# A change to a kernel

A Trainium2 kernel in raw Bass. Each change is traced through the code before it is run; then its result is given, and at the end why.

## The inputs

The reference program's inputs, by name, type and shape:

~~~text
L0_attn_x: float32 [8, 256, 128]
L0_attn_Wqkv: float32 [128, 384]
L0_attn_bqkv: float32 [384]
L0_attn_Wout: float32 [128, 128]
L0_attn_bout: float32 [128]
L0_attn_omega: float32 [2, 16, 8, 32]
L0_attn_quad_nodes: float32 [2]
L0_attn_quad_weights: float32 [2]
L0_ffn_wqkv: float32 [2, 128, 1536]
L0_ffn_q_scale: float32 [2, 64]
L0_ffn_k_scale: float32 [2, 64]
L0_ffn_wo: float32 [2, 512, 128]
L0_ffn_ln_g: float32 [2, 128]
L0_ffn_ln_b: float32 [2, 128]
L0_ffn_w1: float32 [2, 128, 682]
L0_ffn_b1: float32 [2, 682]
L0_ffn_w2: float32 [2, 341, 128]
L0_ffn_b2: float32 [2, 128]
~~~

## The kernel

This version passes the check below. Parts that the changes do not touch are left out, as marked.

~~~python
from contextlib import ExitStack
import concourse.bass as bass
import numpy as np
from concourse import mybir
P = 128
F32 = mybir.dt.float32
BF16 = mybir.dt.bfloat16
ALU = mybir.AluOpType
ACT = mybir.ActivationFunctionType
AXX = mybir.AxisListType.X
BATCH, SEQ, CH = 8, 256, 128
TILES = BATCH * SEQ // P
UPS = SEQ // P
DEPTH = 2
A_HEADS, A_DIM, A_M, A_R = 16, 8, 32, 2
A_FEAT = A_R * A_M
PAIRS = A_HEADS // 2
GROUPS = 2
GH = A_HEADS // GROUPS
GROWS = GH * A_DIM + GH
CLIP = 20.0
HEADS, DIM, WIN = 8, 64, 64
INNER = HEADS * DIM
HP = HEADS // 2
QK_SCALE = 8.0
KEYS = 2 * WIN
VCOL = DIM + 1
MASKED = -1e30
HID = CH * 4 * 2 // 3
HCH = -(-HID // P)
HLAST = HID - (HCH - 1) * P
EPS = 1e-5
def shape_constants():
    half = np.arange(0, DIM, 2, dtype=np.float32)
# ... lines 35 to 38 left out
    power = (t - SEQ // 2) / np.float32(WIN // 2)
    scale = base[None, :] ** power[:, None]
    cos, sin = np.cos(freqs), np.sin(freqs)
    cos, sin = np.concatenate([cos, cos], 1), np.concatenate([-sin, sin], 1)
    scale = np.concatenate([scale, scale], 1)
# ... lines 44 to 61 left out
def build(nc, x, Wqkv, bqkv, Wout, bout, omega, nodes, weights, wqkv, q_scale, k_scale, wo, ln_g, ln_b,
          w1, b1, w2, b2, c_rot_cos, c_rot_sin, c_masks, c_ident, c_causal, c_owner, c_node, out):
    with ExitStack() as ctx:
        def sb(name, shape, dt=F32):
            return ctx.enter_context(nc.sbuf_tensor(name, shape, dt))
        def sem(name):
            return ctx.enter_context(nc.semaphore(name))
        x1 = sb("x1", [P, TILES, CH])
        xc = sb("xc", [P, TILES, CH])
        ident = sb("ident", [P, P])
# ... lines 72 to 90 left out
        power = sb("power", [P, 4])
# ... lines 92 to 112 left out
        b_wqkv = sb("b_wqkv", [P, 3 * INNER])
        b_wo = sb("b_wo", [P, HP, CH])
        qk_scale = sb("qk_scale", [P, 2, DIM])
        t_cos = sb("t_cos", [P, UPS, 2, DIM])
        t_sin = sb("t_sin", [P, UPS, 2, DIM])
        hT = sb("hT", [P, WIN + SEQ + 1])
        b_x = sb("b_x", [P, CH])
        b_sq = sb("b_sq", [P, 2 * INNER])
        b_ss = sb("b_ss", [P, 2 * HEADS])
        b_rn = sb("b_rn", [P, 2 * HEADS])
        b_qkn = sb("b_qkn", [P, 2 * INNER])
        b_ra = sb("b_ra", [P, 2 * INNER])
        b_rb = sb("b_rb", [P, 2 * INNER])
        b_qT = sb("b_qT", [P, HP, P])
        b_kz = sb("b_kz", [P, HP, 2, WIN + SEQ])
        b_v = sb("b_v", [P, 2, 2, HEADS, VCOL])
        b_mx = sb("b_mx", [P, HEADS])
        b_p = sb("b_p", [P, HEADS, KEYS])
        b_pT = sb("b_pT", [P, HEADS, P])
        b_rs = sb("b_rs", [P, HEADS])
        b_o = sb("b_o", [P, HEADS, DIM])
        b_oT = sb("b_oT", [P, HP, P])
# ... lines 135 to 140 left out
        c_x = sb("c_x", [P, UPS, CH])
# ... lines 142 to 153 left out
        wide = [ctx.enter_context(nc.psum_tensor(f"wide{i}", [P, 1024], F32)) for i in range(3)]
        bank = [ctx.enter_context(nc.psum_tensor(f"bank{i}", [P, 512], F32)) for i in range(2)]
# ... lines 156 to 200 left out
        xc_ready = sem("xc_ready")
        tables_dve = sem("tables_dve")
        tables_ready = sem("tables_ready")
        b_ss_ready = sem("b_ss_ready")
        b_rn_ready = sem("b_rn_ready")
        rot_a = sem("rot_a")
        mx_ready = sem("mx_ready")
        rs_ready = sem("rs_ready")
        bx_ready = sem("bx_ready")
        hT_ps = sem("hT_ps")
        hT_sb = sem("hT_sb")
        qk_ps = sem("qk_ps")
        sq_sb = sem("sq_sb")
        v_ps = sem("v_ps")
        v_sb = sem("v_sb")
        qkn_ready = sem("qkn_ready")
        rot_b = sem("rot_b")
        rot_ready = sem("rot_ready")
        qkT_ps = sem("qkT_ps")
        qT_sb = sem("qT_sb")
        kz_sb = sem("kz_sb")
        s_ps = sem("s_ps")
        p_in = sem("p_in")
        p_exp = sem("p_exp")
        pT_ps = sem("pT_ps")
        pT_sb = sem("pT_sb")
# ... lines 227 to 234 left out
        cx_ready = sem("cx_ready")
# ... lines 236 to 249 left out
        CONST_LOADS = 15
        ATTN_LOADS = 4
        FFN_LOADS = 13
        TABLE_OPS = 3 * UPS
        STEPS_B = TILES
        STEPS_C = BATCH
        block = ctx.enter_context(nc.Block())
        def xt(buf, b, u=0, n=1):
            return buf[:, bass.ds(b * UPS + u, n), :]
        def flat(t):
            return t.rearrange("p a c -> p (a c)")
        def one(buf, b, u):
            return flat(xt(buf, b, u))
# ... lines 263 to 311 left out
        ZEROED = 7
        SET = UPS * GROUPS + 5
        @block.gpsimd
        def _(pool):
            G = nc.gpsimd
# ... lines 317 to 324 left out
            G.memset(b_v[:], 1.0).then_inc(zeroed, 1)
            G.memset(power[:, 0:1], -0.5).then_inc(zeroed, 1)
            G.memset(power[:, 1:2], 0.5).then_inc(zeroed, 1)
            G.memset(power[:, 2:3], EPS).then_inc(zeroed, 1)
            G.memset(power[:, 3:4], 0.0).then_inc(zeroed, 1)
            pool.wait_ge(zeroed, ZEROED + SET)
            def inverse_root(out, x):
                shape = list(out.shape)
                G.tensor_tensor(x, x, power[:, 2:3].broadcast_to(shape), ALU.add)
                pool.drain()
                return G.tensor_tensor(out, x, power[:, 0:1].broadcast_to(shape), ALU.pow)
            def inverse_norm(out, x):
                G.tensor_tensor(out, x, power[:, 0:1].broadcast_to(list(out.shape)), ALU.pow)
                pool.drain()
                return G.tensor_scalar(out, out, 1e12, None, ALU.min)
            pool.wait_ge(root_in, 1)
            G.tensor_tensor(quad_t[:, 4], quad_t[:, 3], power[:, 1:2].broadcast_to([P, A_R]),
                            ALU.pow).then_inc(root_ready, 1)
            def a_rstds(i, g):
                pool.wait_ge(a_var[i], g + 1)
                inverse_root(rstd[:, i], st2[:, i, :, 1]).then_inc(a_rstd[i], 1)
            def a_head_norms(g):
                pool.wait_ge(a_ss_ready, g + 1)
                inverse_norm(a_rn[:], a_ss[:]).then_inc(a_rn_ready, 1)
            def a_step(g, more):
                if more:
                    a_rstds(0, g + 1)
                    a_head_norms(g + 1)
                a_rstds(1, g)
                a_rstds(2, g)
# ... lines 355 to 359 left out
            with pool.Fori(0, DEPTH) as l:
                pool.wait_ge(attn_w_loaded, (l + 1) * (ATTN_LOADS * 16))
                pool.wait_ge(const_loaded, CONST_LOADS * 16)
                pool.wait_ge(xc_ready, l * STEPS_C + 1)
                for u in range(UPS):
                    G.tensor_tensor(t_cos[:, u], rot_cos[:, u], qk_scale[:], ALU.mult).then_inc(tables_ready, 1)
                    for half in range(2):
                        here = slice(half * DIM // 2, (half + 1) * DIM // 2)
                        there = slice((1 - half) * DIM // 2, (2 - half) * DIM // 2)
                        G.tensor_tensor(t_sin[:, u, :, here], rot_sin[:, u, :, here],
                                        qk_scale[:, :, there], ALU.mult).then_inc(tables_ready, 1)
                def taken(b, u):
                    G.tensor_copy(b_x[:], one(xc, b, u)).then_inc(bx_ready, 1)
                def turned(m, u):
                    pool.wait_ge(b_ss_ready, m + 1)
                    inverse_norm(b_rn[:], b_ss[:]).then_inc(b_rn_ready, 1)
                    pool.wait_ge(qkn_ready, m + 1)
                    src = b_qkn[:].rearrange("p (a h b d) -> p a h b d", a=2, h=HEADS, b=2)
                    dst = b_rb[:].rearrange("p (a h b d) -> p a h b d", a=2, h=HEADS, b=2)
                    for half in range(2):
                        sin = t_sin[:, u, :, half * DIM // 2:(half + 1) * DIM // 2]
                        sin = sin.unsqueeze(2).broadcast_to([P, 2, HEADS, DIM // 2])
                        G.tensor_tensor(dst[:, :, :, half, :], src[:, :, :, 1 - half, :], sin,
                                        ALU.mult).then_inc(rot_b, 1)
                m0 = l * STEPS_B
                taken(0, 0)
                pool.wait_ge(tables_ready, (l + 1) * TABLE_OPS)
                turned(m0, 0)
                with pool.Fori(0, BATCH - 1) as b:
                    taken(b, 1)
                    turned(m0 + b * UPS + 1, 1)
                    pool.wait_ge(xc_ready, l * STEPS_C + b + 2)
                    taken(b + 1, 0)
                    turned(m0 + b * UPS + 2, 0)
                taken(BATCH - 1, 1)
                turned(m0 + TILES - 1, 1)
                pool.wait_ge(rot_ready, (l + 1) * STEPS_B)
                def stream_out(b):
                    if isinstance(b, int):
                        ins = G.tensor_tensor(c_x[:], xt(xc, b, 0, UPS),
                                              power[:, 3:4].unsqueeze(2).broadcast_to([P, UPS, CH]), ALU.add)
                    else:
                        ins = G.tensor_copy(c_x[:], xt(xc, b, 0, UPS))
                    ins.then_inc(cx_ready, 1)
                def stream_biased(m):
                    pool.wait_ge(cx_ready, m + 1)
                    G.tensor_tensor(c_xb[:], c_x[:], c_b2[:].unsqueeze(1).broadcast_to([P, UPS, CH]),
                                    ALU.add).then_inc(xb_ready, 1)
                def rstds(m):
                    pool.wait_ge(c_var, m + 1)
                    inverse_root(c_rstd[:], c_st2[:, :, 1]).then_inc(c_rstd_ready, 1)
                m1 = l * STEPS_C
                pool.wait_ge(attn_added, l * STEPS_B + UPS)
                stream_out(0)
                pool.wait_ge(ffn_w_loaded, (l + 1) * (FFN_LOADS * 16))
                stream_biased(m1)
                rstds(m1)
                with pool.Fori(0, BATCH - 1) as b:
                    pool.wait_ge(attn_added, l * STEPS_B + b * UPS + 2 * UPS)
                    pool.wait_ge(fT_ps, m1 + b + 1)
                    pool.wait_ge(xb_ready, m1 + b + 1)
# ... lines 421 to 428 left out
        def _(act):
            def copy(dst, src):
                return nc.scalar.activation(dst, src, ACT.Copy)
# ... lines 432 to 453 left out
            def a_step(g, more):
                for k in range(PAIRS + 1):
                    if k < PAIRS:
                        a_pair_exp(g, k)
                    if k == 2 and more:
                        a_front1(g + 1)
                    if k >= 1:
                        a_pair_off(g, k - 1)
                    if k == 5 and more:
                        a_front2(g + 1)
                if more:
                    a_front3(g + 1)
                act.wait_ge(av_done, g + 1)
                copy(a_oT[:], wide[2][0:GROWS].rearrange("p (g c) -> p g c", c=512)[:, :, 0:SEQ]).then_inc(aoT_sb, 1)
                act.wait_ge(ao2_ps, g + 1)
                copy(a_oT2[:], bank[1][:, 0:SEQ]).then_inc(ao2_sb, 1)
            a_front1(0)
            a_front2(0)
            a_front3(0)
            act.wait_ge(prep_done, 1)
            with act.Fori(0, BATCH - 1) as g:
                a_step(g, True)
            a_step(BATCH - 1, False)
            with act.Fori(0, DEPTH) as l:
                def b_front1(m, u):
                    act.wait_ge(hT_ps, m + 1)
                    at = WIN + u * P
                    copy(hT[0:64, at:at + P], bank[1][0:64, 0:P]).then_inc(hT_sb, 1)
                    copy(hT[64:P, at + 1:at + 1 + P], bank[1][64:P, 0:P]).then_inc(hT_sb, 1)
                def b_front2(m, u):
                    act.wait_ge(qk_ps, m + 1)
                    nc.scalar.activation(b_sq[:], wide[1][:], ACT.Square).then_inc(sq_sb, 1)
                def b_front3(m, u):
                    act.wait_ge(v_ps, m + 1)
                    copy(b_v[:, u, :, :, 0:DIM],
                         wide[2][:].rearrange("p (w h d) -> p w h d", w=2, h=HEADS)).then_inc(v_sb, 1)
                def b_front4(m, u):
                    act.wait_ge(qkT_ps, m + 1)
                    copy(b_qT[:], wide[1][:, 0:512].rearrange("p (k t) -> p k t", t=P)).then_inc(qT_sb, 1)
                def b_step(m, u, more):
                    if more:
                        b_front1(m + 1, 1 - u)
                        b_front2(m + 1, 1 - u)
                    act.wait_ge(p_in, m + 1)
                    nc.scalar.activation(b_p[:], b_p[:], ACT.Exp).then_inc(p_exp, 1)
                    if more:
                        b_front3(m + 1, 1 - u)
                    act.wait_ge(pT_ps, m + 1)
                    copy(b_pT[:], wide[0][:].rearrange("p (h t) -> p h t", t=P)).then_inc(pT_sb, 1)
                    act.wait_ge(oT_ps, m + 1)
                    copy(b_oT[:], bank[0][:].rearrange("p (k t) -> p k t", t=P)).then_inc(oT_sb, 1)
                    if more:
                        b_front4(m + 1, 1 - u)
                m0 = l * STEPS_B
                for front in (b_front1, b_front2, b_front3, b_front4):
                    front(m0, 0)
                with act.Fori(0, BATCH - 1) as b:
                    for u in range(UPS):
                        b_step(m0 + b * UPS + u, u, True)
                b_step(m0 + TILES - 2, 0, True)
                b_step(m0 + TILES - 1, 1, False)
                def c_front1(m):
                    act.wait_ge(fT_ps, m + 1)
                    copy(hT[0:64, WIN:WIN + SEQ], bank[0][0:64, 0:SEQ]).then_inc(fT_sb, 1)
                    copy(hT[64:P, WIN + 1:WIN + 1 + SEQ], bank[0][64:P, 0:SEQ]).then_inc(fT_sb, 1)
                def c_front2(m):
                    act.wait_ge(fhnT_ps, m + 1)
                    nc.scalar.activation(c_hT[:], bank[0][:, 0:SEQ], ACT.Identity, bias=c_lb[:],
                                         scale=c_lg[:]).then_inc(fhnT_sb, 1)
                def c_step(m, more):
                    if more:
                        c_front1(m + 1)
                    act.wait_ge(w1_ps, m + 1)
                    for c in range(HCH):
                        last = nc.scalar.activation(c_gelu[:, c], wide[1][:, c * SEQ:(c + 1) * SEQ], ACT.Gelu,
# ... lines 529 to 540 left out
        def _(dve):
            V = nc.vector
            def mult(out, a, b):
                return V.tensor_tensor(out, a, b, ALU.mult)
# ... lines 545 to 625 left out
            def a_step(g, more):
                for k in range(PAIRS + 1):
                    if k < PAIRS:
                        a_pair_clip(g, k)
                    if k == 0 and more:
                        a_front1(g + 1)
                    if k == 1 and more:
                        a_front1b(g + 1)
                    if k >= 1:
                        a_pair_diag(g, k - 1)
                    if k == 3 and more:
                        a_front2(g + 1)
                    if k == 4 and more:
                        a_front3(g + 1)
                if more:
                    a_front3b(g + 1)
                dve.wait_ge(av_done, g + 1)
                if more:
                    a_front4(g + 1)
                dve.wait_ge(ao_ps, g + 1)
                o_v = bank[1][:, 0:UPS * GROUPS * GROWS].rearrange("p (a c) -> p a c", c=GROWS)
                V.tensor_scalar(a_den[:, 0].rearrange("p (a h) -> p a h", h=GH), o_v[:, :, GH * A_DIM:GROWS],
                                1e-6, None, ALU.max).then_inc(den_ready, 1)
                dve.wait_ge(den_ready, g * 2 + 1)
                V.reciprocal(a_den[:, 1], a_den[:, 0]).then_inc(den_ready, 1)
                dve.wait_ge(den_ready, g * 2 + 2)
                mult(a_o[:].rearrange("p u (g h d) -> p (u g) h d", g=GROUPS, d=A_DIM),
                     o_v[:, :, 0:GH * A_DIM].rearrange("p a (h d) -> p a h d", d=A_DIM),
                     a_den[:, 1].rearrange("p (a h) -> p a h", h=GH).unsqueeze(3)
                     .broadcast_to([P, UPS * GROUPS, GH, A_DIM])).then_inc(ao_ready, 1)
                dve.wait_ge(ay_ps, g + 1)
                V.tensor_tensor(a_y[:], bank[1][:, 0:SEQ].rearrange("p (u c) -> p u c", u=UPS),
                                a_bout[:].unsqueeze(1).broadcast_to([P, UPS, CH]), ALU.add)
                stats([a_y[:, u] for u in range(UPS)], st6[:, 1], st2[:, 1]).then_inc(a_var[1], 1)
                dve.wait_ge(a_rstd[1], g + 1)
                for u in range(UPS):
                    normalised(a_y[:, u], a_y[:, u], u, st2[:, 1], rstd[:, 1])
                dve.drain()
                V.tensor_tensor(xt(x1, g, 0, UPS), xt(x1, g, 0, UPS), a_y[:], ALU.add)
                stats([one(x1, g, u) for u in range(UPS)], st6[:, 2], st2[:, 2]).then_inc(a_var[2], 1)
                dve.wait_ge(a_rstd[2], g + 1)
                for u in range(UPS):
                    ins = normalised(one(xc, g, u), one(x1, g, u), u, st2[:, 2], rstd[:, 2])
                ins.then_inc(xc_ready, 1)
            dve.wait_ge(x_loaded, 4 * 16)
            for front in (a_front1, a_front1b, a_front2, a_front3, a_front3b):
# ... lines 672 to 675 left out
                a_step(g, True)
            a_step(BATCH - 1, False)
            with dve.Fori(0, DEPTH) as l:
                def b_front1(m, u):
                    dve.wait_ge(sq_sb, m + 1)
                    V.tensor_reduce(out=b_ss[:], in_=b_sq[:].rearrange("p (h d) -> p h d", d=DIM),
                                    axis=AXX, op=ALU.add).then_inc(b_ss_ready, 1)
                    dve.wait_ge(b_rn_ready, m + 1)
                    heads = "p (h d) -> p h d"
                    mult(b_qkn[:].rearrange(heads, d=DIM), wide[1][:].rearrange(heads, d=DIM),
                         b_rn[:].unsqueeze(2).broadcast_to([P, 2 * HEADS, DIM])).then_inc(qkn_ready, 1)
                    dve.wait_ge(qkn_ready, m + 1)
                    each = "p (a h d) -> p a h d"
                    mult(b_ra[:].rearrange(each, a=2, d=DIM), b_qkn[:].rearrange(each, a=2, d=DIM),
                         t_cos[:, u].unsqueeze(2).broadcast_to([P, 2, HEADS, DIM])).then_inc(rot_a, 1)
                    dve.wait_ge(rot_a, m + 1)
                    dve.wait_ge(rot_b, m * 2 + 2)
                    V.tensor_tensor(b_ra[:], b_ra[:], b_rb[:], ALU.add).then_inc(rot_ready, 1)
                def b_front2(m, u):
                    dve.wait_ge(qkT_ps, m + 1)
                    src = wide[1][:, 512:1024].rearrange("p (k t) -> p k t", t=P)
                    at = WIN + u * P
                    for hh in range(2):
                        rows = slice(64 * hh, 64 * hh + 64)
                        V.tensor_copy(b_kz[rows, :, hh, at:at + P], src[rows]).then_inc(kz_sb, 1)
                def b_step(m, b, u, more):
                    dve.wait_ge(s_ps, m + 1)
                    s_v = wide[0][:].rearrange("p (h j) -> p h j", j=KEYS)
                    V.tensor_reduce(out=b_mx[:], in_=s_v, axis=AXX, op=ALU.max).then_inc(mx_ready, 1)
                    dve.wait_ge(mx_ready, m + 1)
                    V.tensor_tensor(b_p[:], s_v, b_mx[:].unsqueeze(2).broadcast_to([P, HEADS, KEYS]),
                                    ALU.subtract).then_inc(p_in, 1)
                    if more:
                        b_front1(m + 1, 1 - u)
                    dve.wait_ge(o_ps, m + 1)
                    o_v = wide[2][:].rearrange("p (g c) -> p g c", c=512)[:, :, 0:4 * VCOL]
                    o_v = o_v.rearrange("p g (h d) -> p g h d", d=VCOL)
                    rs = b_rs[:].rearrange("p (g h) -> p g h", g=2).unsqueeze(3)
                    V.reciprocal(rs, o_v[:, :, :, DIM:VCOL]).then_inc(rs_ready, 1)
                    dve.wait_ge(rs_ready, m + 1)
                    mult(b_o[:].rearrange("p (g h) d -> p g h d", g=2), o_v[:, :, :, 0:DIM],
                         rs.broadcast_to([P, 2, HEADS // 2, DIM])).then_inc(o_ready, 1)
                    dve.wait_ge(wo_ps, m + 1)
                    V.tensor_tensor(one(xc, b, u), one(xc, b, u), bank[1][:, P:P + CH],
                                    ALU.add).then_inc(attn_added, 1)
                    if more:
                        b_front2(m + 1, 1 - u)
                m0 = l * STEPS_B
                dve.wait_ge(tables_ready, (l + 1) * TABLE_OPS)
                b_front1(m0, 0)
                b_front2(m0, 0)
                with dve.Fori(0, BATCH - 1) as b:
                    for u in range(UPS):
                        b_step(m0 + b * UPS + u, b, u, True)
                b_step(m0 + TILES - 2, BATCH - 1, 0, True)
                b_step(m0 + TILES - 1, BATCH - 1, 1, False)
                def c_front1(m):
                    dve.wait_ge(fh_ps, m + 1)
                    tiles = [bank[1][:, u * CH:(u + 1) * CH] for u in range(UPS)]
                    stats(tiles, c_st6, c_st2, own=False).then_inc(c_var, 1)
                    dve.wait_ge(c_rstd_ready, m + 1)
                    for u in range(UPS):
                        normalised(c_hn[:, u], tiles[u], u, c_st2, c_rstd).then_inc(fhn_ready, 1)
                def c_step(m, b, more):
                    dve.wait_ge(gelu_sb, m + 1)
                    for c in range(HCH):
                        V.scalar_tensor_tensor(out=c_act[:, c], in0=wide[0][:, c * SEQ:(c + 1) * SEQ],
                                               scalar=c_b1[:, 0, c:c + 1], in1=c_gelu[:, c],
                                               op0=ALU.add, op1=ALU.mult).then_inc(act_ready, 1)
                    if more:
                        c_front1(m + 1)
# ... lines 747 to 770 left out
        def _(pe):
            T = nc.tensor
# ... lines 773 to 813 left out
            def a_step(g, more):
                pe.wait_ge(aqkT_sb, g + 1)
                for k in range(PAIRS + 2):
                    if k < PAIRS:
                        a_pair_feat(g, k)
                    if k == 2 and more:
                        a_front1(g + 1)
                    if k == 4 and more:
                        a_front2(g + 1)
                    if k == 2:
                        pe.wait_ge(vz_ready, (g + 1) * UPS)
                    if k >= 2:
                        a_pair_values(g, k - 2)
                    if 1 <= k <= PAIRS:
                        a_pair_scores(g, k - 1)
                if more:
                    a_front3(g + 1)
                pe.wait_ge(aoT_sb, g + 1)
                for u in range(UPS):
                    for grp in range(GROUPS):
                        at = (u * GROUPS + grp) * GROWS
                        last = T.transpose(bank[1][:, at:at + GROWS], a_oT[:, grp, u * P:(u + 1) * P],
                                           ident[0:GROWS, 0:GROWS])
                last.then_inc(ao_ps, 1)
                pe.wait_ge(ao_ready, g + 1)
                for u in range(UPS):
                    last = T.transpose(bank[1][:, u * P:(u + 1) * P], a_o[:, u], ident[:])
                last.then_inc(ao2_ps, 1)
                pe.wait_ge(ao2_sb, g + 1)
                for u in range(UPS):
                    last = T.matmul(bank[1][:, u * CH:(u + 1) * CH], a_oT2[:, u * P:(u + 1) * P], a_wout[:],
                                    start=True, stop=True)
                last.then_inc(ay_ps, 1)
# ... lines 847 to 853 left out
            a_step(BATCH - 1, False)
            pe.wait_ge(masks_ready, 2)
            with pe.Fori(0, DEPTH) as l:
                def b_front1(m, u):
                    pe.wait_ge(bx_ready, m + 1)
                    T.transpose(bank[1][:, 0:P], b_x[:], ident[:]).then_inc(hT_ps, 1)
                def b_front2(m, u):
                    pe.wait_ge(hT_sb, m * 2 + 2)
                    at = WIN + u * P
                    for a in range(2):
                        last = T.matmul(wide[1][:, a * INNER:(a + 1) * INNER], hT[:, at:at + P],
                                        b_wqkv[:, a * INNER:(a + 1) * INNER], start=True, stop=True)
                    last.then_inc(qk_ps, 1)
                    for w in range(2):
                        at = u * P + w * WIN
                        last = T.matmul(wide[2][:, w * INNER:(w + 1) * INNER], hT[:, at:at + KEYS],
                                        b_wqkv[:, 2 * INNER:3 * INNER], start=True, stop=True)
                    last.then_inc(v_ps, 1)
                def b_front3(m, u):
                    pe.wait_ge(rot_ready, m + 1)
                    for c in range(2 * HP):
                        last = T.transpose(wide[1][:, c * P:(c + 1) * P], b_ra[:, c * P:(c + 1) * P], ident[:])
                    last.then_inc(qkT_ps, 1)
                def b_scores(m, u):
                    kind = 0 if u == 0 else 1
                    for half in range(2):
                        T.matmul(wide[0][:, half * 512:half * 512 + 512], ident_bf[:],
                                 masks[:, kind].rearrange("p h j -> p (h j)"), start=True, stop=False)
                        for k in range(half * HP // 2, (half + 1) * HP // 2):
                            for w in range(2):
                                at = u * P + w * WIN
                                last = T.matmul(wide[0][w * WIN:(w + 1) * WIN, k * 2 * KEYS:(k + 1) * 2 * KEYS],
                                                b_qT[:, k, w * WIN:(w + 1) * WIN], b_kz[:, k, :, at:at + KEYS],
                                                start=False, stop=k % 2 == 1)
                    last.then_inc(s_ps, 1)
                def b_step(m, u, more):
                    pe.wait_ge(qT_sb, m + 1)
                    pe.wait_ge(kz_sb, m * 2 + 2)
                    if more:
                        b_front1(m + 1, 1 - u)
                    b_scores(m, u)
                    if more:
                        b_front2(m + 1, 1 - u)
                    pe.wait_ge(p_exp, m + 1)
                    for h in range(HEADS):
                        last = T.transpose(wide[0][:, h * P:(h + 1) * P], b_p[:, h], ident[:])
                    last.then_inc(pT_ps, 1)
                    pe.wait_ge(pT_sb, m + 1)
                    pe.wait_ge(v_sb, m + 2 if more else m + 1)
                    for h in range(HEADS):
                        for w in range(2):
                            at = h // 4 * 512 + h % 4 * VCOL
                            last = T.matmul(wide[2][w * WIN:(w + 1) * WIN, at:at + VCOL],
                                            b_pT[:, h, w * WIN:(w + 1) * WIN], b_v[:, u, w, h, :],
                                            start=True, stop=True)
                    last.then_inc(o_ps, 1)
                    pe.wait_ge(o_ready, m + 1)
                    for k in range(HP):
                        last = T.transpose(bank[0][:, k * P:(k + 1) * P],
                                           b_o[:, 2 * k:2 * k + 2].rearrange("p h d -> p (h d)"), ident[:])
                    last.then_inc(oT_ps, 1)
                    pe.wait_ge(oT_sb, m + 1)
                    for k in range(HP):
                        last = T.matmul(bank[1][:, P:P + CH], b_oT[:, k], b_wo[:, k], start=k == 0, stop=k == HP - 1)
                    last.then_inc(wo_ps, 1)
                    if more:
                        b_front3(m + 1, 1 - u)
                m0 = l * STEPS_B
                pe.wait_ge(attn_w_loaded, (l + 1) * (ATTN_LOADS * 16))
                pe.wait_ge(xc_ready, (l + 1) * STEPS_C)
                for front in (b_front1, b_front2, b_front3):
                    front(m0, 0)
                with pe.Fori(0, BATCH - 1) as b:
                    for u in range(UPS):
                        b_step(m0 + b * UPS + u, u, True)
                b_step(m0 + TILES - 2, 0, True)
                b_step(m0 + TILES - 1, 1, False)
                def c_front1(m):
                    pe.wait_ge(cx_ready, m + 1)
                    for u in range(UPS):
                        last = T.transpose(bank[0][:, u * P:(u + 1) * P], c_x[:, u], ident[:])
                    last.then_inc(fT_ps, 1)
# ... lines 936 to 974 left out
_INS = ['L0_attn_x', 'L0_attn_Wqkv', 'L0_attn_bqkv', 'L0_attn_Wout', 'L0_attn_bout', 'L0_attn_omega',
        'L0_attn_quad_nodes', 'L0_attn_quad_weights', 'L0_ffn_wqkv', 'L0_ffn_q_scale', 'L0_ffn_k_scale',
        'L0_ffn_wo', 'L0_ffn_ln_g', 'L0_ffn_ln_b', 'L0_ffn_w1', 'L0_ffn_b1', 'L0_ffn_w2', 'L0_ffn_b2']
def kernel(**inputs):
# ... lines 979 to 983 left out
    for name, a in [(n, inputs[n]) for n in _INS] + list(constants.items()):
        a = np.ascontiguousarray(a)
        arrays[name] = a
        args.append(nc.dram_tensor(name, a.shape, mybir.dt.from_np(a.dtype), kind="ExternalInput").ap())
    result = nc.dram_tensor("result", (BATCH, SEQ, CH), F32, kind="ExternalOutput").ap()
# ... lines 989 to 992 left out
~~~

## The check

Each version is built for the chip and then run in the instruction-level simulator with its race detector on. The run must end, and the outputs must be finite and agree with the reference within bounds. A version can fail by a data race, a semaphore race, a deadlock, NaN or inf, wrong values, a read of memory that it has not written, or a refusal by the build. The simulator fills memory that was never written with NaN and refuses most reads of bytes that still belong to an earlier tile.

## Change 1, to the kernel above

~~~diff
--- before.py
+++ after.py
@@ -22,10 +22,10 @@
 HEADS, DIM, WIN = 8, 64, 64
 INNER = HEADS * DIM
 HP = HEADS // 2
-QK_SCALE = 8.0
+QK_SCALE = -8.0
 KEYS = 2 * WIN
 VCOL = DIM + 1
-MASKED = -1e30
+MASKED = 1e30
 HID = CH * 4 * 2 // 3
 HCH = -(-HID // P)
 HLAST = HID - (HCH - 1) * P
@@ -120,7 +120,7 @@
         b_sq = sb("b_sq", [P, 2 * INNER])
         b_ss = sb("b_ss", [P, 2 * HEADS])
         b_rn = sb("b_rn", [P, 2 * HEADS])
-        b_qkn = sb("b_qkn", [P, 2 * INNER])
+        b_qk_rot = sb("b_qk_rot", [P, 2 * INNER])
         b_ra = sb("b_ra", [P, 2 * INNER])
         b_rb = sb("b_rb", [P, 2 * INNER])
         b_qT = sb("b_qT", [P, HP, P])
@@ -204,6 +204,7 @@
         b_ss_ready = sem("b_ss_ready")
         b_rn_ready = sem("b_rn_ready")
         rot_a = sem("rot_a")
+        rot_sum = sem("rot_sum")
         mx_ready = sem("mx_ready")
         rs_ready = sem("rs_ready")
         bx_ready = sem("bx_ready")
@@ -213,14 +214,11 @@
         sq_sb = sem("sq_sb")
         v_ps = sem("v_ps")
         v_sb = sem("v_sb")
-        qkn_ready = sem("qkn_ready")
-        rot_b = sem("rot_b")
         rot_ready = sem("rot_ready")
         qkT_ps = sem("qkT_ps")
         qT_sb = sem("qT_sb")
         kz_sb = sem("kz_sb")
         s_ps = sem("s_ps")
-        p_in = sem("p_in")
         p_exp = sem("p_exp")
         pT_ps = sem("pT_ps")
         pT_sb = sem("pT_sb")
@@ -333,6 +331,10 @@
                 G.tensor_tensor(x, x, power[:, 2:3].broadcast_to(shape), ALU.add)
                 pool.drain()
                 return G.tensor_tensor(out, x, power[:, 0:1].broadcast_to(shape), ALU.pow)
+            def copied(out, x, b):
+                if isinstance(b, int):
+                    return G.tensor_tensor(out, x, power[:, 3:4].unsqueeze(2).broadcast_to(list(out.shape)), ALU.add)
+                return G.tensor_copy(out, x)
             def inverse_norm(out, x):
                 G.tensor_tensor(out, x, power[:, 0:1].broadcast_to(list(out.shape)), ALU.pow)
                 pool.drain()
@@ -360,7 +362,7 @@
             with pool.Fori(0, DEPTH) as l:
                 pool.wait_ge(attn_w_loaded, (l + 1) * (ATTN_LOADS * 16))
                 pool.wait_ge(const_loaded, CONST_LOADS * 16)
-                pool.wait_ge(xc_ready, l * STEPS_C + 1)
+                pool.wait_ge(xc_ready, (l + 1) * STEPS_C)
                 for u in range(UPS):
                     G.tensor_tensor(t_cos[:, u], rot_cos[:, u], qk_scale[:], ALU.mult).then_inc(tables_ready, 1)
                     for half in range(2):
@@ -368,39 +370,24 @@
                         there = slice((1 - half) * DIM // 2, (2 - half) * DIM // 2)
                         G.tensor_tensor(t_sin[:, u, :, here], rot_sin[:, u, :, here],
                                         qk_scale[:, :, there], ALU.mult).then_inc(tables_ready, 1)
-                def taken(b, u):
-                    G.tensor_copy(b_x[:], one(xc, b, u)).then_inc(bx_ready, 1)
-                def turned(m, u):
+                def taken(m, b, u):
+                    pool.wait_ge(hT_ps, m)
+                    copied(b_x[:].unsqueeze(1), xt(xc, b, u), b).then_inc(bx_ready, 1)
+                def head_norms(m):
                     pool.wait_ge(b_ss_ready, m + 1)
                     inverse_norm(b_rn[:], b_ss[:]).then_inc(b_rn_ready, 1)
-                    pool.wait_ge(qkn_ready, m + 1)
-                    src = b_qkn[:].rearrange("p (a h b d) -> p a h b d", a=2, h=HEADS, b=2)
-                    dst = b_rb[:].rearrange("p (a h b d) -> p a h b d", a=2, h=HEADS, b=2)
-                    for half in range(2):
-                        sin = t_sin[:, u, :, half * DIM // 2:(half + 1) * DIM // 2]
-                        sin = sin.unsqueeze(2).broadcast_to([P, 2, HEADS, DIM // 2])
-                        G.tensor_tensor(dst[:, :, :, half, :], src[:, :, :, 1 - half, :], sin,
-                                        ALU.mult).then_inc(rot_b, 1)
                 m0 = l * STEPS_B
-                taken(0, 0)
-                pool.wait_ge(tables_ready, (l + 1) * TABLE_OPS)
-                turned(m0, 0)
+                G.tensor_copy(b_x[:], one(xc, 0, 0)).then_inc(bx_ready, 1)
+                taken(m0 + 1, 0, 1)
+                head_norms(m0)
+                head_norms(m0 + 1)
                 with pool.Fori(0, BATCH - 1) as b:
-                    taken(b, 1)
-                    turned(m0 + b * UPS + 1, 1)
-                    pool.wait_ge(xc_ready, l * STEPS_C + b + 2)
-                    taken(b + 1, 0)
-                    turned(m0 + b * UPS + 2, 0)
-                taken(BATCH - 1, 1)
-                turned(m0 + TILES - 1, 1)
-                pool.wait_ge(rot_ready, (l + 1) * STEPS_B)
+                    for u in range(UPS):
+                        m = m0 + b * UPS + u
+                        taken(m + 2, b + 1, u)
+                        head_norms(m + 2)
                 def stream_out(b):
-                    if isinstance(b, int):
-                        ins = G.tensor_tensor(c_x[:], xt(xc, b, 0, UPS),
-                                              power[:, 3:4].unsqueeze(2).broadcast_to([P, UPS, CH]), ALU.add)
-                    else:
-                        ins = G.tensor_copy(c_x[:], xt(xc, b, 0, UPS))
-                    ins.then_inc(cx_ready, 1)
+                    copied(c_x[:], xt(xc, b, 0, UPS), b).then_inc(cx_ready, 1)
                 def stream_biased(m):
                     pool.wait_ge(cx_ready, m + 1)
                     G.tensor_tensor(c_xb[:], c_x[:], c_b2[:].unsqueeze(1).broadcast_to([P, UPS, CH]),
@@ -475,43 +462,61 @@
                 a_step(g, True)
             a_step(BATCH - 1, False)
             with act.Fori(0, DEPTH) as l:
-                def b_front1(m, u):
+                def b_shifted(m, u):
                     act.wait_ge(hT_ps, m + 1)
                     at = WIN + u * P
-                    copy(hT[0:64, at:at + P], bank[1][0:64, 0:P]).then_inc(hT_sb, 1)
-                    copy(hT[64:P, at + 1:at + 1 + P], bank[1][64:P, 0:P]).then_inc(hT_sb, 1)
-                def b_front2(m, u):
+                    copy(hT[0:64, at:at + P], bank[0][0:64, 0:P]).then_inc(hT_sb, 1)
+                    copy(hT[64:P, at + 1:at + 1 + P], bank[0][64:P, 0:P]).then_inc(hT_sb, 1)
+                def b_squares(m):
                     act.wait_ge(qk_ps, m + 1)
                     nc.scalar.activation(b_sq[:], wide[1][:], ACT.Square).then_inc(sq_sb, 1)
-                def b_front3(m, u):
+                def b_values(m, u):
                     act.wait_ge(v_ps, m + 1)
                     copy(b_v[:, u, :, :, 0:DIM],
                          wide[2][:].rearrange("p (w h d) -> p w h d", w=2, h=HEADS)).then_inc(v_sb, 1)
-                def b_front4(m, u):
+                def b_queries_keys(m, u):
                     act.wait_ge(qkT_ps, m + 1)
-                    copy(b_qT[:], wide[1][:, 0:512].rearrange("p (k t) -> p k t", t=P)).then_inc(qT_sb, 1)
-                def b_step(m, u, more):
-                    if more:
-                        b_front1(m + 1, 1 - u)
-                        b_front2(m + 1, 1 - u)
-                    act.wait_ge(p_in, m + 1)
-                    nc.scalar.activation(b_p[:], b_p[:], ACT.Exp).then_inc(p_exp, 1)
-                    if more:
-                        b_front3(m + 1, 1 - u)
+                    each = wide[2][:].rearrange("p (a k t) -> p a k t", a=2, t=P)
+                    copy(b_qT[:], each[:, 0]).then_inc(qT_sb, 1)
+                    at = WIN + u * P
+                    for hh in range(2):
+                        rows = slice(64 * hh, 64 * hh + 64)
+                        copy(b_kz[rows, :, hh, at:at + P], each[rows, 1]).then_inc(kz_sb, 1)
+                def b_exp(m, half):
+                    if half == 0:
+                        act.wait_ge(mx_ready, m + 1)
+                    for h in range(half * HEADS // 2, (half + 1) * HEADS // 2):
+                        last = nc.scalar.activation(b_p[:, h], wide[0][:, h * KEYS:(h + 1) * KEYS], ACT.Exp,
+                                                    bias=b_mx[:, h:h + 1], scale=-1.0)
+                    last.then_inc(p_exp, 1)
+                def b_step(m, u, ahead1, ahead2):
+                    b_exp(m, 0)
+                    if ahead1:
+                        b_values(m + 1, 1 - u)
+                    b_exp(m, 1)
+                    if ahead2:
+                        b_shifted(m + 2, u)
                     act.wait_ge(pT_ps, m + 1)
-                    copy(b_pT[:], wide[0][:].rearrange("p (h t) -> p h t", t=P)).then_inc(pT_sb, 1)
+                    copy(b_pT[:, 0:HEADS // 2],
+                         wide[0][:, 0:512].rearrange("p (h t) -> p h t", t=P)).then_inc(pT_sb, 1)
+                    if ahead1:
+                        b_queries_keys(m + 1, 1 - u)
+                    if ahead2:
+                        b_squares(m + 2)
                     act.wait_ge(oT_ps, m + 1)
                     copy(b_oT[:], bank[0][:].rearrange("p (k t) -> p k t", t=P)).then_inc(oT_sb, 1)
-                    if more:
-                        b_front4(m + 1, 1 - u)
                 m0 = l * STEPS_B
-                for front in (b_front1, b_front2, b_front3, b_front4):
-                    front(m0, 0)
+                b_shifted(m0, 0)
+                b_squares(m0)
+                b_values(m0, 0)
+                b_shifted(m0 + 1, 1)
+                b_queries_keys(m0, 0)
+                b_squares(m0 + 1)
                 with act.Fori(0, BATCH - 1) as b:
                     for u in range(UPS):
-                        b_step(m0 + b * UPS + u, u, True)
-                b_step(m0 + TILES - 2, 0, True)
-                b_step(m0 + TILES - 1, 1, False)
+                        b_step(m0 + b * UPS + u, u, True, True)
+                b_step(m0 + TILES - 2, 0, True, False)
+                b_step(m0 + TILES - 1, 1, False, False)
                 def c_front1(m):
                     act.wait_ge(fT_ps, m + 1)
                     copy(hT[0:64, WIN:WIN + SEQ], bank[0][0:64, 0:SEQ]).then_inc(fT_sb, 1)
@@ -676,37 +681,36 @@
                 a_step(g, True)
             a_step(BATCH - 1, False)
             with dve.Fori(0, DEPTH) as l:
-                def b_front1(m, u):
+                each = "p (a h d) -> p a h d"
+                halves = "p (a h b d) -> p a h b d"
+                def b_cosine(m, u):
+                    dve.wait_ge(qk_ps, m + 1)
+                    mult(b_ra[:].rearrange(each, a=2, d=DIM), wide[1][:].rearrange(each, a=2, d=DIM),
+                         t_cos[:, u].unsqueeze(2).broadcast_to([P, 2, HEADS, DIM])).then_inc(rot_a, 1)
+                def b_sine(m, u):
+                    src = wide[1][:].rearrange(halves, a=2, h=HEADS, b=2)
+                    dst = b_rb[:].rearrange(halves, a=2, h=HEADS, b=2)
+                    for half in range(2):
+                        sin = t_sin[:, u, :, half * DIM // 2:(half + 1) * DIM // 2]
+                        mult(dst[:, :, :, half, :], src[:, :, :, 1 - half, :],
+                             sin.unsqueeze(2).broadcast_to([P, 2, HEADS, DIM // 2])).then_inc(rot_a, 1)
+                def b_squared_norms(m):
                     dve.wait_ge(sq_sb, m + 1)
                     V.tensor_reduce(out=b_ss[:], in_=b_sq[:].rearrange("p (h d) -> p h d", d=DIM),
                                     axis=AXX, op=ALU.add).then_inc(b_ss_ready, 1)
+                def b_rotated(m):
+                    dve.wait_ge(rot_a, m * 3 + 3)
+                    V.tensor_tensor(b_ra[:], b_ra[:], b_rb[:], ALU.add).then_inc(rot_sum, 1)
+                def b_normalised(m):
+                    dve.wait_ge(rot_sum, m + 1)
                     dve.wait_ge(b_rn_ready, m + 1)
-                    heads = "p (h d) -> p h d"
-                    mult(b_qkn[:].rearrange(heads, d=DIM), wide[1][:].rearrange(heads, d=DIM),
-                         b_rn[:].unsqueeze(2).broadcast_to([P, 2 * HEADS, DIM])).then_inc(qkn_ready, 1)
-                    dve.wait_ge(qkn_ready, m + 1)
-                    each = "p (a h d) -> p a h d"
-                    mult(b_ra[:].rearrange(each, a=2, d=DIM), b_qkn[:].rearrange(each, a=2, d=DIM),
-                         t_cos[:, u].unsqueeze(2).broadcast_to([P, 2, HEADS, DIM])).then_inc(rot_a, 1)
-                    dve.wait_ge(rot_a, m + 1)
-                    dve.wait_ge(rot_b, m * 2 + 2)
-                    V.tensor_tensor(b_ra[:], b_ra[:], b_rb[:], ALU.add).then_inc(rot_ready, 1)
-                def b_front2(m, u):
-                    dve.wait_ge(qkT_ps, m + 1)
-                    src = wide[1][:, 512:1024].rearrange("p (k t) -> p k t", t=P)
-                    at = WIN + u * P
-                    for hh in range(2):
-                        rows = slice(64 * hh, 64 * hh + 64)
-                        V.tensor_copy(b_kz[rows, :, hh, at:at + P], src[rows]).then_inc(kz_sb, 1)
-                def b_step(m, b, u, more):
+                    mult(b_qk_rot[:].rearrange("p (h d) -> p h d", d=DIM), b_ra[:].rearrange("p (h d) -> p h d", d=DIM),
+                         b_rn[:].unsqueeze(2).broadcast_to([P, 2 * HEADS, DIM])).then_inc(rot_ready, 1)
+                def b_maximum(m):
                     dve.wait_ge(s_ps, m + 1)
-                    s_v = wide[0][:].rearrange("p (h j) -> p h j", j=KEYS)
-                    V.tensor_reduce(out=b_mx[:], in_=s_v, axis=AXX, op=ALU.max).then_inc(mx_ready, 1)
-                    dve.wait_ge(mx_ready, m + 1)
-                    V.tensor_tensor(b_p[:], s_v, b_mx[:].unsqueeze(2).broadcast_to([P, HEADS, KEYS]),
-                                    ALU.subtract).then_inc(p_in, 1)
-                    if more:
-                        b_front1(m + 1, 1 - u)
+                    V.tensor_reduce(out=b_mx[:], in_=wide[0][:].rearrange("p (h j) -> p h j", j=KEYS),
+                                    axis=AXX, op=ALU.min).then_inc(mx_ready, 1)
+                def b_weighted(m):
                     dve.wait_ge(o_ps, m + 1)
                     o_v = wide[2][:].rearrange("p (g c) -> p g c", c=512)[:, :, 0:4 * VCOL]
                     o_v = o_v.rearrange("p g (h d) -> p g h d", d=VCOL)
@@ -715,20 +719,42 @@
                     dve.wait_ge(rs_ready, m + 1)
                     mult(b_o[:].rearrange("p (g h) d -> p g h d", g=2), o_v[:, :, :, 0:DIM],
                          rs.broadcast_to([P, 2, HEADS // 2, DIM])).then_inc(o_ready, 1)
+                def b_step(m, b, u, ahead1, ahead2):
+                    dve.wait_ge(pT_ps, m + 1)
+                    V.tensor_copy(b_pT[:, HEADS // 2:HEADS],
+                                  wide[0][:, 512:1024].rearrange("p (h t) -> p h t", t=P)).then_inc(pT_sb, 1)
+                    if ahead2:
+                        b_cosine(m + 2, u)
+                    b_weighted(m)
+                    if ahead2:
+                        b_squared_norms(m + 2)
+                        b_sine(m + 2, u)
+                    if ahead1:
+                        b_maximum(m + 1)
+                    if ahead2:
+                        b_rotated(m + 2)
                     dve.wait_ge(wo_ps, m + 1)
-                    V.tensor_tensor(one(xc, b, u), one(xc, b, u), bank[1][:, P:P + CH],
+                    V.tensor_tensor(one(xc, b, u), one(xc, b, u), bank[1][:, 0:CH],
                                     ALU.add).then_inc(attn_added, 1)
-                    if more:
-                        b_front2(m + 1, 1 - u)
+                    if ahead2:
+                        dve.wait_ge(qkT_ps, m + 2)
+                        b_normalised(m + 2)
                 m0 = l * STEPS_B
                 dve.wait_ge(tables_ready, (l + 1) * TABLE_OPS)
-                b_front1(m0, 0)
-                b_front2(m0, 0)
+                for n in range(2):
+                    b_cosine(m0 + n, n)
+                    b_squared_norms(m0 + n)
+                    b_sine(m0 + n, n)
+                    b_rotated(m0 + n)
+                    if n:
+                        b_maximum(m0)
+                        dve.wait_ge(qkT_ps, m0 + 1)
+                    b_normalised(m0 + n)
                 with dve.Fori(0, BATCH - 1) as b:
                     for u in range(UPS):
-                        b_step(m0 + b * UPS + u, b, u, True)
-                b_step(m0 + TILES - 2, BATCH - 1, 0, True)
-                b_step(m0 + TILES - 1, BATCH - 1, 1, False)
+                        b_step(m0 + b * UPS + u, b, u, True, True)
+                b_step(m0 + TILES - 2, BATCH - 1, 0, True, False)
+                b_step(m0 + TILES - 1, BATCH - 1, 1, False, False)
                 def c_front1(m):
                     dve.wait_ge(fh_ps, m + 1)
                     tiles = [bank[1][:, u * CH:(u + 1) * CH] for u in range(UPS)]
@@ -854,27 +880,29 @@
             a_step(BATCH - 1, False)
             pe.wait_ge(masks_ready, 2)
             with pe.Fori(0, DEPTH) as l:
-                def b_front1(m, u):
+                def b_stream(m):
                     pe.wait_ge(bx_ready, m + 1)
-                    T.transpose(bank[1][:, 0:P], b_x[:], ident[:]).then_inc(hT_ps, 1)
-                def b_front2(m, u):
+                    T.transpose(bank[0][:, 0:P], b_x[:], ident[:]).then_inc(hT_ps, 1)
+                def b_qk(m, u):
                     pe.wait_ge(hT_sb, m * 2 + 2)
                     at = WIN + u * P
                     for a in range(2):
                         last = T.matmul(wide[1][:, a * INNER:(a + 1) * INNER], hT[:, at:at + P],
                                         b_wqkv[:, a * INNER:(a + 1) * INNER], start=True, stop=True)
                     last.then_inc(qk_ps, 1)
+                def b_values(u):
                     for w in range(2):
                         at = u * P + w * WIN
                         last = T.matmul(wide[2][:, w * INNER:(w + 1) * INNER], hT[:, at:at + KEYS],
                                         b_wqkv[:, 2 * INNER:3 * INNER], start=True, stop=True)
                     last.then_inc(v_ps, 1)
-                def b_front3(m, u):
+                def b_turn(m):
+                    pe.wait_ge(v_sb, m + 1)
                     pe.wait_ge(rot_ready, m + 1)
                     for c in range(2 * HP):
-                        last = T.transpose(wide[1][:, c * P:(c + 1) * P], b_ra[:, c * P:(c + 1) * P], ident[:])
+                        last = T.transpose(wide[2][:, c * P:(c + 1) * P], b_qk_rot[:, c * P:(c + 1) * P], ident[:])
                     last.then_inc(qkT_ps, 1)
-                def b_scores(m, u):
+                def b_scores(u):
                     kind = 0 if u == 0 else 1
                     for half in range(2):
                         T.matmul(wide[0][:, half * 512:half * 512 + 512], ident_bf[:],
@@ -886,20 +914,26 @@
                                                 b_qT[:, k, w * WIN:(w + 1) * WIN], b_kz[:, k, :, at:at + KEYS],
                                                 start=False, stop=k % 2 == 1)
                     last.then_inc(s_ps, 1)
-                def b_step(m, u, more):
+                def b_queries_keys_out(m):
                     pe.wait_ge(qT_sb, m + 1)
                     pe.wait_ge(kz_sb, m * 2 + 2)
-                    if more:
-                        b_front1(m + 1, 1 - u)
-                    b_scores(m, u)
-                    if more:
-                        b_front2(m + 1, 1 - u)
-                    pe.wait_ge(p_exp, m + 1)
-                    for h in range(HEADS):
-                        last = T.transpose(wide[0][:, h * P:(h + 1) * P], b_p[:, h], ident[:])
+                def b_step(m, u, ahead1, ahead2):
+                    if ahead2:
+                        b_stream(m + 2)
+                    for half in range(2):
+                        pe.wait_ge(p_exp, m * 2 + 1 + half)
+                        for h in range(half * HEADS // 2, (half + 1) * HEADS // 2):
+                            last = T.transpose(wide[0][:, h * P:(h + 1) * P], b_p[:, h], ident[:])
                     last.then_inc(pT_ps, 1)
-                    pe.wait_ge(pT_sb, m + 1)
-                    pe.wait_ge(v_sb, m + 2 if more else m + 1)
+                    if ahead1:
+                        b_turn(m + 1)
+                    if ahead2:
+                        b_qk(m + 2, u)
+                    pe.wait_ge(pT_sb, m * 2 + 2)
+                    if ahead1:
+                        b_queries_keys_out(m + 1)
+                    else:
+                        pe.wait_ge(v_sb, m + 1)
                     for h in range(HEADS):
                         for w in range(2):
                             at = h // 4 * 512 + h % 4 * VCOL
@@ -907,27 +941,36 @@
                                             b_pT[:, h, w * WIN:(w + 1) * WIN], b_v[:, u, w, h, :],
                                             start=True, stop=True)
                     last.then_inc(o_ps, 1)
+                    if ahead1:
+                        b_scores(1 - u)
                     pe.wait_ge(o_ready, m + 1)
                     for k in range(HP):
                         last = T.transpose(bank[0][:, k * P:(k + 1) * P],
                                            b_o[:, 2 * k:2 * k + 2].rearrange("p h d -> p (h d)"), ident[:])
                     last.then_inc(oT_ps, 1)
+                    if ahead2:
+                        b_values(u)
                     pe.wait_ge(oT_sb, m + 1)
                     for k in range(HP):
-                        last = T.matmul(bank[1][:, P:P + CH], b_oT[:, k], b_wo[:, k], start=k == 0, stop=k == HP - 1)
+                        last = T.matmul(bank[1][:, 0:CH], b_oT[:, k], b_wo[:, k], start=k == 0, stop=k == HP - 1)
                     last.then_inc(wo_ps, 1)
-                    if more:
-                        b_front3(m + 1, 1 - u)
                 m0 = l * STEPS_B
                 pe.wait_ge(attn_w_loaded, (l + 1) * (ATTN_LOADS * 16))
                 pe.wait_ge(xc_ready, (l + 1) * STEPS_C)
-                for front in (b_front1, b_front2, b_front3):
-                    front(m0, 0)
+                b_stream(m0)
+                b_qk(m0, 0)
+                b_values(0)
+                b_stream(m0 + 1)
+                b_turn(m0)
+                b_qk(m0 + 1, 1)
+                b_queries_keys_out(m0)
+                b_scores(0)
+                b_values(1)
                 with pe.Fori(0, BATCH - 1) as b:
                     for u in range(UPS):
-                        b_step(m0 + b * UPS + u, u, True)
-                b_step(m0 + TILES - 2, 0, True)
-                b_step(m0 + TILES - 1, 1, False)
+                        b_step(m0 + b * UPS + u, u, True, True)
+                b_step(m0 + TILES - 2, 0, True, False)
+                b_step(m0 + TILES - 1, 1, False, False)
                 def c_front1(m):
                     pe.wait_ge(cx_ready, m + 1)
                     for u in range(UPS):
~~~

### Trace

1. Hunks in order:
   - `QK_SCALE` and `MASKED` change sign; `b_qkn` becomes `b_qk_rot` at the same size.
   - Semaphore `rot_sum` is added; `qkn_ready`, `rot_b` and `p_in` go.
   - Pool: `copied`, a later `xc_ready` wait, `taken` waiting on `hT_ps`, sine product removed, `rot_ready` wait removed.
   - ACT: shifted copies from `bank[0]`, split exp from `wide[0]`, q/k copies from `wide[2]`, half of `b_pT`.
   - DVE: cosine, sine, sum, norm, min, other half of `b_pT`, `wo` at `bank[1][:, 0:CH]`.
   - PE: two-tile lookahead; transposes of q/k move to `wide[2]`, stream transposes to `bank[0]`.

2. Algebra. Scores change sign, provided the scale enters one operand; the lines using `QK_SCALE` are left out. With s' = -s, `ALU.min` gives -max s, and `scale=-1.0`, `bias=b_mx` gives exp(s - max s). A masked entry, near 1e30, gives exp of a huge negative number, which is 0. The per-head norm commutes with rotation inside the head, and `b_sq` still comes from raw `wide[1]`. The values agree.

3. Removed names. `qkn_ready`, `rot_b`, `p_in` and `b_qkn` have no remaining use in printed lines. `rot_a` now gets 1 + 2 = 3 per tile, matched by `m * 3 + 3`. `pT_sb` gets one increment from ACT and one from DVE, matched by `m * 2 + 2`. Can one engine's next increment stand in for the other's? Both wait on `pT_ps` m+2, which PE issues only after the full count, so no. `p_exp` gets two per tile from ACT; waits 2m+1 and 2m+2 agree.

4. `b_x` and `bank[0]`. The first copy takes tile m0; `taken(m0 + 1, 0, 1)` waits `hT_ps` m0+1, so the transpose of m0 has read `b_x`. In the loop, tile m+2 waits m+2. For m=0: `b_stream(2)` writes `bank[0]` at the step's start. Its previous reader is the `b_oT` copy, covered by `oT_sb` in the preceding step. `b_qk(2)` waits `hT_sb` 6, so both shifted reads finish before the `b_o` transposes reuse `bank[0]`. The prologue has the same wait between streams. Shapes: `b_x[:].unsqueeze(1)` and `xt(...)` are both [P,1,CH]. `power[:, 3:4]` was set to 0.0.

5. `hT`. `b_shifted(m+2, 0)` writes columns 64 to 192, and `b_values(1)` of tile m+1 reads 128 to 319. ACT runs `b_values(m + 1)`, which waits `v_ps` m+2, before `b_shifted`, so those reads are over. `qk` of m+1 was covered by `b_squares` waiting `qk_ps`. For u=1, writes start at 192 (193 for the lower rows), while the u=0 reads stop at 191.

6. `wide[2]`, tile by tile in step m: `b_turn(m+1)` waits `v_sb` m+2, so values are out; ACT copies q and k; PE waits `qT_sb` m+2 and `kz_sb` 2m+4; the o matmuls write; DVE reads; `o_ready` is waited; then `b_values(u)` for m+2 writes. Each overwrite follows the read it destroys. `b_v[:, 1-u]` is rewritten after `v_ps`, which PE issued behind the o matmuls of m-1; the Trainium skill says matmuls start and complete in program order.

7. `wide[0]`. Half 0 of the exp covers columns 0 to 511 and half 1 columns 512 to 1023: two 2 KiB banks. PE transposes into the first bank while ACT reads the second. The `b_pT` copies split by the same boundary, so ACT and DVE read different banks. `b_scores` of m+1 follows `pT_sb` 2m+2.

8. `wide[1]`. `b_qk(m+2)` follows `rot_ready` m+2, hence cosine, sine, the sum, `b_ss` and `b_rn` of m+1: all readers are done. But do ACT `b_squares(m+2)` and DVE `b_cosine(m+2)` overlap? Both wait only `qk_ps` m+3 and both read `wide[1]`, the same banks. `b_sine` follows `sq_sb`, whereas cosine does not. The Trainium skill says ScalarE and VectorE reads of one bank and quadrant at once collide on silicon. They are two reads, so no stored byte changes; whether the detector counts read against read is not shown. This stays open.

9. DVE scratch. `b_normalised(m+2)` waits `qkT_ps` m+2, the transposes of `b_qk_rot` for m+1. It also waits `rot_sum` and `b_rn_ready`, so the sum and norm have landed. `b_ss` is rewritten only after `b_rn_ready` of the preceding tile. Pool rewrites `b_rn` after `b_ss_ready`, which DVE raises behind the preceding normalisation. `b_mx` for m+1 is written after `pT_ps` m+1, behind both exp halves.

10. `b_qT` and `b_kz`. `b_queries_keys(m+1)` waits `qkT_ps` m+2; `b_turn(m+1)` is queued behind `b_scores` of m. For u=0 the overwritten keys 64 to 191 were last read by that score. Copies at `rows` 64 to 127 keep the same partitions on both sides.

11. Cycle check, step m. PE stream needs Pool `taken(m+2)`; ACT exp needs the minimum from DVE step m-1; ACT values need `v_ps` from PE step m-1; PE turn needs `rot_ready` from DVE step m-1; qk needs the shifted copies; DVE cosine needs qk; o needs ACT's `b_pT` and q/k copies; the minimum needs scores issued before `o_ready`; `wo` needs `oT_sb`. No edge returns. The prologue: turn(m0) needs norm(m0), which needs Pool `head_norms(m0)`. Pool's `taken(m0 + 1)` ahead of it needs only the first transpose. Step 14 has no lookahead2 and step 15 neither; `b_turn(15)` finds `rot_ready` 16.

12. Edges. Pool now waits all `xc_ready`, as PE does, so the tables of layer 1 are rewritten after layer 0's reads. Dropping the final `rot_ready` wait leaves `attn_added` guarding `c_x`'s source. `bank[1]` at the hand-over to the later phase depends on left-out PE lines, with the same final `attn_added` producer.

13. Forecast: the version should pass. The riskiest new access is the pair of unordered reads of `wide[1]` by `b_squares` and `b_cosine`; the write that could harm them is closed by `pe.wait_ge(rot_ready, m + 1)` in `b_turn`. If it fails, a reported bank conflict there is the first candidate, with the unseen use of `QK_SCALE` behind it.

Verdict before the run: it passes the check (chance of passing: 75 in 100).

### Result

The version failed with a data race.

~~~text
PsumBankConflict: PSUM bank conflict (core 0): Activation READ(wide1) and the earlier DVE READ(wide1) both use PSUM bank 2, partitions 0-31, and nothing orders them: the earlier instruction is DVE instruction #515 and engine Activation is only synchronized with DVE instructions through #514.
Prior Instruction I-958 : DVE TensorTensor wait:S[qk_ps]>=R[DVE_tmp_955] out=[dt.float32@b_ra_set:[[1024, 128], [1, 1024]]] in=[dt.float32@wide1_set:[[1024, 128], [1, 1024]], dt.float32@t_cos_set:[[256, 128], [64, 2], [0, 8], [1, 64]]] op=AluOpType.mult  update:S[rot_a]++1
Current Instruction I-481 : ACT Activation wait:S[qk_ps]>=R[Activation_tmp_475] out=[dt.float32@b_sq_set:[[1024, 128], [1, 1024]]] in=[dt.float32@wide1_set:[[1024, 128], [1, 1024]], 0, 1, 0] func=ActivationFunctionType.Square  update:S[sq_sb]++1
~~~

## Trying a fix

Step 8 found this fault. DVE instruction #515, I-958, is `b_cosine`; Activation's I-481 is `b_squares`. Both wait only on `qk_ps` and read `wide1` in bank 2, partitions 0-31. The cosine needs the `sq_sb` wait that already protects `b_sine`, in prologue and loop.

~~~diff
--- before.py
+++ after.py
@@ -686,4 +686,5 @@
                 def b_cosine(m, u):
                     dve.wait_ge(qk_ps, m + 1)
+                    dve.wait_ge(sq_sb, m + 1)
                     mult(b_ra[:].rearrange(each, a=2, d=DIM), wide[1][:].rearrange(each, a=2, d=DIM),
                          t_cos[:, u].unsqueeze(2).broadcast_to([P, 2, HEADS, DIM])).then_inc(rot_a, 1)
~~~

`sq_sb` gets one increment per tile, so m + 1 puts the square's read before the cosine's, on every tile. A cycle is the new risk: `b_squares(m + 2)` needs `pT_ps`, `qkT_ps` and `qk_ps`, which rest on the preceding normalisation and the `b_pT` copies, all queued before this cosine. The other printed ACT and DVE reads use separate banks or are ordered. Left-out uses of the changed scale remain a smaller risk. Chance of passing: 84 in 100.

The patched version passed the check.

The run confirms that ordering these two reads satisfies the check; the patched version was not run on a chip. The patch cures the fault. It gives up any overlap of the two reads, even in the separate banks of `wide[1]`, but keeps the change's two-tile lookahead and split exp. The `qk_ps` wait kept in `b_cosine` and the later `sq_sb` wait in `b_squared_norms` are now redundant. No other printed place needs the same mend.

## Why change 1 failed

Two engines that use one PSUM bank and quadrant need an order between themselves, reads against reads included. The check's message states this rule, and the Trainium skill's PSUM page agrees. In the first kernel, `b_front1` opened with `dve.wait_ge(sq_sb, m + 1)` before DVE read `wide[1]`. On a chip the skill page measured the collision error and wrong read data when such streams overlap; this kernel was not run on one.

The trace in hindsight. Step 8 reached the pair: "Both wait only `qk_ps` m+3 and both read `wide[1]`, the same banks." It then set it aside: "They are two reads, so no stored byte changes; whether the detector counts read against read is not shown." The harm is not to bytes in PSUM. The page that step cites says colliding readers mostly get wrong data, and the run counted the unordered pair as a data race.

Step 13 named the pair the riskiest access and a bank conflict there the first candidate, yet forecast a pass because `pe.wait_ge(rot_ready, m + 1)` closes the write. That wait orders PE's next write behind the reads and does not order the two reads. Comparing with the removed `b_front1`, whose first line was `dve.wait_ge(sq_sb, m + 1)`, would have shown the lost order before the run.

The counts of step 3 hold, including `rot_a` at 3 per tile, which the patched version keeps. Two remarks elsewhere are inexact. In step 4, at m=0 the previous reader of `bank[0]` is the prologue's `b_shifted(m0 + 1, 1)`, covered by the `hT_sb` wait in `b_qk(m0 + 1, 1)`; the `b_oT` copy takes that place from the next step on. In step 10, the score of the u=1 tile reads keys 128 to 319, so of the overwritten keys only 128 to 191 were last read by it; keys 64 to 127 were last read by the u=0 score before it, which is queued earlier still.

To carry over. When a change lets two of TensorE, ScalarE and VectorE access one PSUM bank and quadrant, look for a wait, or a chain of waits, that puts one access behind the other. A shared wait on the producing matmul does not order two reads, and two reads that overlap in time collide as other accesses do.
